# A change to a kernel

A Trainium2 kernel in raw Bass for eight cores. Each change is traced through the code before it is run; then its result is given, and at the end why.

## The inputs

From the reference program:

~~~python
kernel_name = 'mk_prb_d1_jaxref_1024_48b3e3'
def setup_inputs(seed: int = 0):
    np.random.seed(seed)
    _w = jnp.asarray
    def _L0_attn_setup():
        import jax, jax.numpy as jnp
        import numpy as np
        B, L, D, N = (2, 2048, 1024, 16)
        H = D // N
        THETA = 10000.0
        def apply_rope(x):
            l, h = (x.shape[-2], x.shape[-1])
            freqs = THETA ** (-jnp.arange(0, h, 2, dtype=jnp.float32) / h)
            ang = jnp.arange(l, dtype=jnp.float32)[:, None] * freqs
            cos, sin = (jnp.cos(ang), jnp.sin(ang))
            x_even = x[..., 0::2]
            x_odd = x[..., 1::2]
            out_even = cos * x_even - sin * x_odd
            out_odd = sin * x_even + cos * x_odd
            return jnp.stack((out_even, out_odd), axis=-1).reshape(x.shape)
        key = jax.random.key(seed)
        ks = jax.random.split(key, 9)
        s = 0.02
        return {'x': jax.random.normal(ks[0], (B, L, D), dtype=jnp.float32), 'Wq': jax.random.normal(ks[1], (D, D), dtype=jnp.float32) * s, 'bq': jax.random.normal(ks[2], (D,), dtype=jnp.float32) * s, 'Wk': jax.random.normal(ks[3], (D, D), dtype=jnp.float32) * s, 'bk': jax.random.normal(ks[4], (D,), dtype=jnp.float32) * s, 'Wv': jax.random.normal(ks[5], (D, D), dtype=jnp.float32) * s, 'bv': jax.random.normal(ks[6], (D,), dtype=jnp.float32) * s, 'Wo': jax.random.normal(ks[7], (D, D), dtype=jnp.float32) * s, 'bo': jax.random.normal(ks[8], (D,), dtype=jnp.float32) * s, 'scale': jnp.ones((1,), dtype=jnp.float32) * H ** (-0.5)}
    _L0_attn_in = _L0_attn_setup()
    def _L0_ffn_setup():
        import jax, jax.numpy as jnp
        import numpy as np
        THRESHOLD = 0.1
        key = jax.random.key(seed)
        k1, k2, k3 = jax.random.split(key, 3)
        B, S, D, E = (4, 4096, 1024, 8)
        inputs = jax.random.normal(k1, (B, S, D), dtype=jnp.float32)
        gate_w = jax.random.normal(k2, (D, E), dtype=jnp.float32) * 0.02
        gate_b = jnp.zeros((E,), dtype=jnp.float32)
        expert_w = jax.random.normal(k3, (E, D, D), dtype=jnp.float32) * 0.02
        expert_b = jnp.zeros((E, D), dtype=jnp.float32)
        return {'inputs': inputs, 'gate_w': gate_w, 'gate_b': gate_b, 'expert_w': expert_w, 'expert_b': expert_b}
    _L0_ffn_in = _L0_ffn_setup()
    _d = {
        "L0_attn_x": _L0_attn_in["x"],
        "L0_attn_Wq": _L0_attn_in["Wq"],
        "L0_attn_bq": _L0_attn_in["bq"],
        "L0_attn_Wk": _L0_attn_in["Wk"],
        "L0_attn_bk": _L0_attn_in["bk"],
        "L0_attn_Wv": _L0_attn_in["Wv"],
        "L0_attn_bv": _L0_attn_in["bv"],
        "L0_attn_Wo": _L0_attn_in["Wo"],
        "L0_attn_bo": _L0_attn_in["bo"],
        "L0_attn_scale": _L0_attn_in["scale"],
        "L0_ffn_gate_w": _L0_ffn_in["gate_w"],
        "L0_ffn_gate_b": _L0_ffn_in["gate_b"],
        "L0_ffn_expert_w": _L0_ffn_in["expert_w"],
        "L0_ffn_expert_b": _L0_ffn_in["expert_b"],
    }
    _x0 = _d["L0_attn_x"]
    _d["L0_attn_x"] = jax.random.normal(jax.random.fold_in(jax.random.key(seed), 1), (16, 2048, 1024), dtype=_x0.dtype)
    del _x0
    return _d
~~~

## The kernel

This version passes the check below. Parts that the changes do not touch are left out, as marked.

~~~python
import numpy as np
from contextlib import ExitStack
import concourse.bass as bass
import concourse.mybir as mybir
from concourse.bass_utils import run_bass_kernel_spmd
F32 = mybir.dt.float32
BF16 = mybir.dt.bfloat16
AF = mybir.ActivationFunctionType
ALU = mybir.AluOpType
AX = mybir.AxisListType
BC = 2
L = 2048
DM = 1024
NH = 16
HD = 64
NP = 8
NWIN = 4
NT = 16
NFC = 8
NQ = 4
VW = 129
NSLOT = 160
FILL = 12
LAG_T = 2
LAG_W = 6
WIN0 = (0, 2, 6, 12)
def slot_list():
    return [(dc, win, ds) for dc in range(NP) for win in range(NWIN) for ds in range(2 * win + 2)]
def tail_steps(s):
    out = []
    lag = LAG_W if s == 0 else NT
    for k in range(NT + lag):
        if k < NT:
            out.append(("moe", 1, 7, k))
        if s == 0 and 0 <= k - LAG_T < NT:
            out.append(("ln", 0, 0, k - LAG_T))
        if k == lag - 1 and s == 0:
            out.append(("bv", 1, 0, 0))
        if 0 <= k - lag < NT:
            out.append(("wo", 1, 8, k - lag))
    if s == 0:
        for tt in range(NT):
            out.append(("v0", 0, 0, tt))
        out.append(("bv", 0, 0, 0))
    for tt in range(NT):
        out.append(("wo", 0, 8, tt))
    return out
def group_numbers():
    num = {}
    for s in range(BC):
        for icol in range(2):
            for e in range(8):
                if (icol, e) != (1, 7):
                    for tt in range(NT):
                        num[(s, icol, e, tt)] = len(num)
        for kind, icol, e, tt in tail_steps(s):
            if kind in ("moe", "wo"):
                num[(s, icol, e, tt)] = len(num)
    return num
def build_program():
    nc = bass.Bass("TRN2", target_bir_lowering=False, detect_race_conditions=False,
                   dynamic_dma_scratch_size=8192)
    def din(name, shape):
        return nc.dram_tensor(name, list(shape), F32, kind="ExternalInput").ap()
    x_d = din("x", (BC, L, DM))
    wqk_d = din("wqk", (4, 128, 4096))
    wv_d = din("wv", (128, NFC * DM))
    wex_d = din("wex", (9, 2, 128, NFC * 512))
    gw_d = din("gw", (128, 64))
# ... lines 70 to 76 left out
    idn_d = din("idn", (128, 128))
# ... lines 78 to 80 left out
    out_d = nc.dram_tensor("out", [BC, L, DM], F32, kind="ExternalOutput").ap()
    part_d = nc.dram_tensor("part", [BC, L, 512], F32, kind="Internal").ap()
    rec_d = nc.dram_tensor("rec", [BC * NP, 2 * L], BF16, kind="Internal").ap()
    es = ExitStack()
    def sb(name, shape, dt):
        return es.enter_context(nc.sbuf_tensor("s_" + name, list(shape), dt))
    def sem(name):
        return es.enter_context(nc.semaphore(name))
    xnT = sb("xnT", (128, NFC * L), BF16)
    qo = sb("qo", (128, NP * L), BF16)
    kT = sb("kT", (128, NP * L), BF16)
    kTf = kT[:, :].bitcast(F32)
    vh = sb("vh", (128, NT * NP * VW), BF16)
    R1 = sb("R1", (128, 8192), F32)
# ... lines 95 to 98 left out
    W = [sb("w0", (128, 4096), BF16), sb("w1", (128, 4096), BF16)]
    Z = sb("Z", (128, 8192), BF16)
    rb = Z[:, 4096:6144]
    SM = Z[:, 6144:8192].bitcast(F32)
    XS = sb("XS", (128, 2048), F32)
    sqb = XS[:, :].bitcast(BF16)
    XT = sb("XT", (128, 2048), BF16)
# ... lines 106 to 109 left out
    idb = sb("idb", (128, 128), BF16)
    tri = sb("tri", (128, 256), BF16)
    gws = sb("gws", (128, 64), BF16)
# ... lines 113 to 121 left out
    st12 = sb("st12", (128, 24), F32)
    mvar = sb("mvar", (128, 4), F32)
    lr1 = sb("lr1", (128, 2), F32)
    lr2 = sb("lr2", (128, 2), F32)
    rstd = sb("rstd", (128, 2), F32)
    nmr = sb("nmr", (128, 2), F32)
# ... lines 128 to 137 left out
    RS = sb("RS", (128, 64), F32)
    RR = sb("RR", (128, 32), BF16)
    P = [es.enter_context(nc.psum_tensor("P%d" % i, [128, 512], F32)) for i in range(8)]
    OA, OB = P[6], P[7]
    AI = AF.Identity
    GN = group_numbers()
    SLOTS = slot_list()
    def pt(m, kp, h):
        o = ((m % 2) * 4 + kp * 2 + h) * 512
        return Z[:, o:o + 512]
    def done_in(m):
        return range(FILL * m // 8, FILL * (m + 1) // 8)
    s_cb = sem("cb")
    s_cf = sem("cf")
    s_ms = sem("ms")
    s_wv = sem("wv_")
    s_w = [sem("wl0"), sem("wl1")]
    s_cs = sem("cs")
    s_xl = [sem("xl0"), sem("xl1")]
    s_bn = sem("bn")
    s_ag = sem("ag")
    s_ep = sem("ep")
    s_va = sem("va")
    s_rs = sem("rs")
    s_nm = sem("nm")
    s_xn = sem("xn")
    s_tp = sem("tp")
    s_xt = sem("xt")
    s_vp = sem("vp")
    s_ve = sem("ve")
# ... lines 168 to 178 left out
    s_sp = sem("sp_")
# ... lines 180 to 194 left out
    s_sc = sem("sc")
    s_ex = sem("ex")
    s_mk = sem("mk")
    s_av = sem("av")
    s_ob = sem("ob")
    s_sm = sem("sm")
    s_sd = [sem("sd0"), sem("sd1")]
    s_rr = sem("rr")
    s_rd = sem("rd")
    s_rb = sem("rb_")
    s_on = sem("on")
    s_mo = sem("mo")
    s_ac = sem("ac")
    s_ax = [sem("ax%d" % i) for i in range(4)]
    s_ps = [sem("ps0"), sem("ps1")]
# ... lines 210 to 214 left out
    def half_no(s, t, qd, half):
        return ((s * 2 + t) * NQ + qd) * 2 + half
    def item_no(s, t, qd, win):
        return ((s * 2 + t) * NQ + qd) * NWIN + win
    def load_no(s, kind, icol, e):
        if kind == "qk":
            return s * 22 + e
        return s * 22 + (4 + icol * 8 + e if e < 8 else 21 - icol)
    def win_no(s, dc, win):
        return (s * NP + dc) * NWIN + win
    def tensor_program(t):
        def transposes(s, tt):
            n = s * NT + tt
            t.wait_ge(s_xn, n + 1)
            if n >= 2:
                t.wait_ge(s_xt, n - 1)
            bank = P[2 + tt % 2][:, :].bitcast(BF16)
            for fc in range(NFC):
                mm = t.transpose(bank[:, fc * 128:(fc + 1) * 128],
                                 XT[:, (tt % 2) * 1024 + fc * 128:(tt % 2) * 1024 + (fc + 1) * 128],
                                 idb[:, :])
            mm.then_inc(s_tp, 1)
        def v_group(s, half, tt):
            g = s * 32 + half * NT + tt
            if g >= 2:
                t.wait_ge(s_ve, g - 1)
            if half == 0 and tt == 0:
                t.wait_ge(s_wv, 16 * (s + 1))
            bank = P[4 + tt % 2]
            for fc in range(NFC):
                mm = t.matmul(bank[:, 0:512], xnT[:, fc * L + tt * 128: fc * L + (tt + 1) * 128],
                              Z[:, fc * DM + half * 512: fc * DM + half * 512 + 512],
                              start=(fc == 0), stop=(fc == NFC - 1))
            mm.then_inc(s_vp, 1)
        def gate(s, tt):
            if s > 0 and tt == 0:
                t.wait_ge(s_ob, win_no(s, 0, 0))
                t.wait_ge(s_sm, win_no(s, 0, 0))
            for fc in range(NFC):
                mm = t.matmul(P[7][:, tt * 8:(tt + 1) * 8],
                              xnT[:, fc * L + tt * 128: fc * L + (tt + 1) * 128],
                              gws[:, fc * 8:(fc + 1) * 8], start=(fc == 0), stop=(fc == NFC - 1))
            if tt == NT - 1:
                mm.then_inc(s_gl, 1)
        def stats(h):
            t.wait_ge(s_sq, h + 1)
            if h > 0:
                t.wait_ge(s_sr, h)
            o = (h % 2) * 2048
            for eo in range(2):
                for w2 in range(2):
                    mm = t.matmul(P[6][32 * w2:32 * w2 + 32, 0:512], e32[:, :],
                                  sqb[:, o + eo * 1024 + w2 * 512: o + eo * 1024 + w2 * 512 + 512],
                                  start=(eo == 0), stop=(eo == 1))
            mm.then_inc(s_sp, 1)
        def wait_weights(ld):
            t.wait_ge(s_w[ld % 2], 16 * (ld // 2 + 1))
# ... lines 272 to 294 left out
        def experts(s):
            for icol in range(2):
                for e in range(8):
                    if (icol, e) != (1, 7):
                        for tt in range(NT):
                            yield from group(s, icol, e, tt)
# ... lines 301 to 314 left out
        def values(s, m):
# ... lines 316 to 332 left out
            if last:
                mm.then_inc(s_av, 1)
        t.wait_ge(s_cb, 16 * 6)
        t.wait_ge(s_ms, 3)
        for s in range(BC):
            if s == 0:
                for k in range(NT + 1):
                    if k < NT:
                        transposes(0, k)
                    if k >= 1:
                        t.wait_ge(s_xt, k)
                        v_group(0, 0, k - 1)
                        gate(0, k - 1)
# ... lines 346 to 425 left out
    def vector_program(v):
        def moments(s, tt):
            n = s * NT + tt
            xs = XS[:, (tt % 2) * 1024:(tt % 2 + 1) * 1024]
            b = tt % 2
            v.wait_ge(s_xl[b], 16 * (n // 2 + 1))
            if n >= 2:
                v.wait_ge(s_nm, n - 1)
                v.wait_ge(s_rs, n - 1)
            v.bn_stats(st12[:, b * 12:b * 12 + 6], xs[:, 0:512])
            v.bn_stats(st12[:, b * 12 + 6:b * 12 + 12], xs[:, 512:1024]).then_inc(s_bn, 1)
            v.wait_ge(s_bn, n + 1)
            v.bn_aggr(mvar[:, b * 2:b * 2 + 2], st12[:, b * 12:b * 12 + 12]).then_inc(s_ag, 1)
            v.wait_ge(s_ag, n + 1)
            v.tensor_scalar(lr1[:, b:b + 1], mvar[:, b * 2 + 1:b * 2 + 2], 1e-5, None,
                            op0=ALU.add).then_inc(s_ep, 1)
            v.wait_ge(s_ep, n + 1)
            v.reciprocal(lr2[:, b:b + 1], lr1[:, b:b + 1]).then_inc(s_va, 1)
        def shift(s, tt):
            n = s * NT + tt
            b = tt % 2
            v.wait_ge(s_rs, n + 1)
            if n >= 2:
                v.wait_ge(s_xn, n - 1)
            v.tensor_scalar(nmr[:, b:b + 1], mvar[:, b * 2:b * 2 + 1], rstd[:, b:b + 1], -1.0,
                            op0=ALU.mult, op1=ALU.mult).then_inc(s_nm, 1)
        def stat_max(h):
            tq = h // 8 % 2
            col = tq * 8 + h % 8
            v.wait_ge(s_sp, h + 1)
            if h >= 16:
                v.wait_ge(s_m2, h // 16)
            v.reduce_max(stat[:, col:col + 1], P[6][0:64, 0:512], axis=AX.X).then_inc(s_sr, 1)
        def evict(s, icol, e, tt):
            g = GN[(s, icol, e, tt)]
            a = R1[:, tt * 512:(tt + 1) * 512]
            bank = P[g % 2]
            v.wait_ge(s_mo, g + 1)
            if e == 0:
                if tt % 4 == 0:
                    v.wait_ge(s_ax[tt // 4], 64 * (2 * s + icol + 1))
            elif e < 8 or icol == 1:
                v.wait_ge(s_ac, GN[(s, icol, e - 1, tt)] + 1)
            else:
                a = kTf[:, tt * 512:(tt + 1) * 512]
                if tt % 4 == 0:
                    v.wait_ge(s_pl[tt // 4], 64 * (s + 1))
            if e < 8:
                v.scalar_tensor_tensor(a, bank[:, 0:512], wcol[:, tt * 8 + e: tt * 8 + e + 1], a,
                                       op0=ALU.mult, op1=ALU.add).then_inc(s_ac, 1)
            else:
                v.tensor_tensor(a, a, bank[:, 0:512], op=ALU.add).then_inc(s_ac, 1)
        def sums(s, dc, win):
            w = win_no(s, dc, win)
            o = (w % 2) * 512
            v.wait_ge(s_av, w + 1)
            if w >= 2:
                v.wait_ge(s_sd[w % 2], 32 * (w // 2))
            v.tensor_copy(SM[64:65, o:o + 512], OA[64:65, 0:512])
            v.tensor_copy(SM[32:64, o:o + 512], OB[32:64, 0:512]).then_inc(s_sm, 1)
        def recip(s, dc):
            w = win_no(s, dc, 3)
            p = s * NP + dc
            v.wait_ge(s_sd[0], 32 * (w // 2 + 1))
            v.wait_ge(s_sd[1], 32 * (w // 2 + 1))
            if p > 0:
                v.wait_ge(s_rd, 16 * p)
            with nc.allow_low_precision(reason="reciprocal in f32 internally, one rounding"):
                v.reciprocal(RR[:, :], RS[:, (p % 2) * 32:(p % 2) * 32 + 32]).then_inc(s_rr, 1)
        def scale_out(s, dc):
            p = s * NP + dc
            v.wait_ge(s_rb, 32 * (p + 1))
            v.wait_ge(s_ob, win_no(s, dc, 3) + 1)
            o = qo[:, dc * L:(dc + 1) * L]
            v.tensor_tensor(o, o, rb, op=ALU.mult).then_inc(s_on, 1)
        def mask(s, m, kp):
            dc, win, ds = SLOTS[m]
            kc = ds * 2 + kp
            if kc >= 4 * win:
                off = (kc - 4 * win) * 128
                v.wait_ge(s_ex, 2 * (s * NSLOT + m) + kp + 1)
                o = ((m % 2) * 4 + kp * 2) * 512
                blk = Z[:, o:o + 1024].rearrange("p (h c) -> p h c", h=2)[:, :, off:off + 128]
                v.tensor_tensor(blk, blk, tri[:, :].rearrange("p (h c) -> p h c", h=2),
                                op=ALU.mult).then_inc(s_mk, 1)
        v.memset(ones[:, :], 1.0).then_inc(s_ms, 1)
        v.memset(aug[:, :], 1.0).then_inc(s_ms, 1)
        v.wait_ge(s_ms, 3)
        v.wait_ge(s_cf, 16 * 4)
        v.wait_ge(s_cb, 16 * 6)
        for s in range(BC):
            if s == 0:
                moments(0, 0)
                for tt in range(NT):
                    if tt + 1 < NT:
                        moments(0, tt + 1)
                    shift(0, tt)
            v.wait_ge(s_cs, 32 * (s + 1))
            for tq in range(2):
# ... lines 525 to 529 left out
                for qd in range(NQ):
                    bE = bqk[:, tq * 8 + qd * 2: tq * 8 + qd * 2 + 1]
                    bO = bqk[:, tq * 8 + qd * 2 + 1: tq * 8 + qd * 2 + 2]
                    for win in range(NWIN):
                        it = item_no(s, tq, qd, win)
                        E, O = P[(it % 2) * 2], P[(it % 2) * 2 + 1]
# ... lines 536 to 606 left out
            for m in range(NSLOT):
# ... lines 608 to 617 left out
                if dc > 0:
                    if WIN0[win] + ds == 3:
                        recip(s, dc - 1)
                    if WIN0[win] + ds == 6:
                        scale_out(s, dc - 1)
            sums(s, NP - 1, NWIN - 1)
            done = 0
            for kind, icol, e, tt in tail_steps(s):
                if kind == "moe":
                    evict(s, icol, e, tt)
                    if tt == 1:
                        recip(s, NP - 1)
                    if tt == 4:
                        scale_out(s, NP - 1)
                    if s == 0:
                        moments(1, tt)
                        if tt >= 1:
                            shift(1, tt - 1)
                        if tt == NT - 1:
                            shift(1, tt)
# ... lines 638 to 643 left out
    def scalar_program(sc):
        def normalise(s, tt):
            n = s * NT + tt
            b = tt % 2
            sc.wait_ge(s_va, n + 1)
            if n >= 2:
                sc.wait_ge(s_nm, n - 1)
            sc.activation(rstd[:, b:b + 1], lr2[:, b:b + 1], AF.Sqrt).then_inc(s_rs, 1)
            sc.wait_ge(s_nm, n + 1)
            if n >= 2:
                sc.wait_ge(s_tp, n - 1)
            sc.activation(XT[:, b * 1024:(b + 1) * 1024], XS[:, b * 1024:(b + 1) * 1024], AI,
                          bias=nmr[:, b:b + 1], scale=rstd[:, b:b + 1]).then_inc(s_xn, 1)
        def spread(s, tt):
            n = s * NT + tt
            sc.wait_ge(s_tp, n + 1)
            if s > 0:
                sc.wait_ge(s_mo, GN[(s - 1, 1, 7, tt)] + 1)
            sc.activation(xnT[:, :].rearrange("p (f l) -> p f l", f=NFC)[:, :, tt * 128:(tt + 1) * 128],
                          P[2 + tt % 2][:, :].bitcast(BF16).rearrange("p (f l) -> p f l", f=NFC),
                          AI).then_inc(s_xt, 1)
        def v_out(s, half, tt):
            sc.wait_ge(s_vp, s * 32 + half * NT + tt + 1)
            src = P[4 + tt % 2][:, :].rearrange("p (c h d) -> p c h d", c=4, h=2)
            o = (tt * NP + half * 4) * VW
            dst = vh[:, o:o + 4 * VW].rearrange("p (c w) -> p c w", c=4)
            sc.activation(dst[:, :, 0:64], src[:, :, 0, :], AI)
            sc.activation(dst[:, :, 65:129], src[:, :, 1, :], AI).then_inc(s_ve, 1)
        def out_rows(s, dc, win):
            w = win_no(s, dc, win)
            sl = slice(dc * L + win * 512, dc * L + (win + 1) * 512)
            sc.wait_ge(s_av, w + 1)
            sc.activation(qo[0:64, sl], OA[0:64, 0:512], AI)
            sc.activation(qo[64:128, sl], OB[64:128, 0:512], AI).then_inc(s_ob, 1)
        sc.wait_ge(s_ms, 3)
        for s in range(BC):
            if s == 0:
                for k in range(NT + 2):
                    if k < NT:
                        normalise(0, k)
                    if 1 <= k <= NT:
                        spread(0, k - 1)
                    if k >= 2:
                        v_out(0, 0, k - 2)
            for h in range(s * 16, s * 16 + 16):
                o = (h % 2) * 2048
                sc.wait_ge(s_ro, 2 * h + 2)
                if h >= 2:
                    sc.wait_ge(s_sp, h - 1)
                sc.activation(sqb[:, o:o + 1024], stg[:, o:o + 1024], AF.Square)
                sc.activation(sqb[:, o + 1024:o + 2048], stg[:, o + 1024:o + 2048],
# ... lines 695 to 719 left out
            if s == 0:
                for k in range(NT + 1):
                    if k < NT:
# ... lines 723 to 727 left out
    def pool_program(g):
        def load(ld, src):
            g.dma_start(out=W[ld % 2][:, :], in_=src).then_inc(s_w[ld % 2], 16)
        def load_expert(s, icol, e):
            load(load_no(s, "ex", icol, e), wex_d[e, icol])
        def send_sums(s, dc, win):
            w = win_no(s, dc, win)
            p = s * NP + dc
            o = (w % 2) * 512
            g.wait_ge(s_sm, w + 1)
            if w >= 8 and win == 0:
                g.wait_ge(s_rr, p - 1)
            for h, row in ((0, 64), (1, 63)):
                c = (p % 2) * 32 + h * 16 + win * 4
                g.dma_start(out=RS[:, c:c + 4],
                            in_=SM[row:row + 1, o:o + 512].rearrange("o (p j) -> o p j", j=4)
                            ).then_inc(s_sd[w % 2], 16)
        def send_recip(s, dc):
            p = s * NP + dc
            g.wait_ge(s_rr, p + 1)
            g.dma_start(out=rec_d[p].rearrange("(c p j) -> p c j", c=8, j=4),
                        in_=RR[:, :].rearrange("p (c j) -> p c j", j=4)).then_inc(s_rd, 16)
        def spread_recip(s, dc):
            p = s * NP + dc
            g.wait_ge(s_rd, 16 * (p + 1))
            if p > 0:
                g.wait_ge(s_on, p)
            for h in range(2):
                g.dma_start(out=rb[h * 64:h * 64 + 64, :],
                            in_=rec_d[p:p + 1, h * L:(h + 1) * L].to_broadcast([64, L])
                            ).then_inc(s_rb, 16)
        g.dma_start(out=idb[:, :], in_=idn_d).then_inc(s_cb, 16)
        g.dma_start(out=Z[:, :], in_=wv_d).then_inc(s_wv, 16)
        g.memset(vh[:, 64::VW], 1.0).then_inc(s_ms, 1)
        g.dma_start(out=gws[:, :], in_=gw_d).then_inc(s_cb, 16)
        load(0, wqk_d[0])
        load(1, wqk_d[1])
        for dst, src in ((tri, tri_d), (e32, e32_d), (bvz, bvz_d), (ebx, ebx_d)):
            g.dma_start(out=dst[:, :], in_=src).then_inc(s_cb, 16)
        for s in range(BC):
            for tq in range(2):
                for qd in range(NQ):
# ... lines 770 to 782 left out
                    if qd % 2 == 1:
                        g.wait_ge(s_po, item_no(s, tq, qd, NWIN - 1) + 1)
                        if tq == 0:
                            load(load_no(s, "qk", 0, 2 + qd // 2), wqk_d[2 + qd // 2])
                        else:
                            load_expert(s, 0, qd // 2)
            for m in range(NSLOT):
                dc, win, ds = SLOTS[m]
                if ds == 0 and m > 0:
                    pd, pw, _ = SLOTS[m - 1]
                    send_sums(s, pd, pw)
                if dc > 0:
                    if WIN0[win] + ds == 4:
                        send_recip(s, dc - 1)
                    if WIN0[win] + ds == 5:
                        spread_recip(s, dc - 1)
                for k in done_in(m):
                    if k % NT == NT - 1:
                        p = k // NT
                        g.wait_ge(s_mo, GN[(s, p // 8, p % 8, NT - 1)] + 1)
                        if p + 2 < 16:
                            load_expert(s, (p + 2) // 8, (p + 2) % 8)
                        else:
                            load_expert(s, 1, 8)
            send_sums(s, NP - 1, NWIN - 1)
            send_recip(s, NP - 1)
            spread_recip(s, NP - 1)
            if s == 0:
                g.wait_ge(s_on, NP)
                g.dma_start(out=Z[:, :], in_=wv_d).then_inc(s_wv, 16)
            g.wait_ge(s_mo, GN[(s, 1, 7, NT - 1)] + 1)
            load_expert(s, 0, 8)
            if s == 0:
                g.wait_ge(s_mo, GN[(s, 1, 8, NT - 1)] + 1)
                load(22, wqk_d[0])
                g.wait_ge(s_mo, GN[(s, 0, 8, NT - 1)] + 1)
                load(23, wqk_d[1])
    def sync_program(y):
        def x_load(s, tt):
            n = s * NT + tt
            if tt >= 2:
                y.wait_ge(s_xn, n - 1)
            elif s > 0:
                y.wait_ge(s_sp, 16 * s)
            y.dma_start(out=XS[:, (tt % 2) * 1024:(tt % 2 + 1) * 1024],
                        in_=x_d[s, tt * 128:(tt + 1) * 128, :]).then_inc(s_xl[tt % 2], 16)
        def tables():
            y.dma_start(out=Ct, in_=ct_d).then_inc(s_cs, 16)
            y.dma_start(out=St, in_=st_d).then_inc(s_cs, 16)
        def acc_load(s, icol, tt):
            y.dma_start(out=R1[:, tt * 512:(tt + 1) * 512],
                        in_=x_d[s, tt * 128:(tt + 1) * 128,
                                icol * 512:(icol + 1) * 512]).then_inc(s_ax[tt // 4], 16)
        for tt in range(NT):
            x_load(0, tt)
            if tt == 1:
                for dst, src in ((bqk, bqk_d), (gbt, gb_d), (eye, eye_d), (scl, scl_d)):
                    y.dma_start(out=dst[:, :], in_=src).then_inc(s_cf, 16)
            if tt == 10:
                tables()
        for s in range(BC):
# ... lines 844 to 863 left out
            for tt in range(NT + 1):
                if tt < NT:
                    y.wait_ge(s_ac, GN[(s, 0, 7, tt)] + 1)
                    y.dma_start(out=part_d[s, tt * 128:(tt + 1) * 128, :],
                                in_=R1[:, tt * 512:(tt + 1) * 512]).then_inc(s_ps[tt % 2], 16)
                if tt >= 1:
                    y.wait_ge(s_ps[(tt - 1) % 2], 16 * (s * 8 + (tt - 1) // 2 + 1))
                    acc_load(s, 1, tt - 1)
            y.wait_ge(s_sc, 2 * NSLOT * (s + 1))
            for tt in range(NT):
                y.dma_start(out=kTf[:, tt * 512:(tt + 1) * 512],
                            in_=part_d[s, tt * 128:(tt + 1) * 128, :]).then_inc(s_pl[tt // 4], 16)
            if s == 0:
                x_load(1, 0)
                x_load(1, 1)
            for kind, icol, e, tt in tail_steps(s):
                if kind == "ln" and tt + 2 < NT:
                    x_load(1, tt + 2)
                elif kind == "v0" and tt == 0:
                    y.wait_ge(s_o1, 16 * NT)
                    tables()
                elif kind == "wo":
                    y.wait_ge(s_ac, GN[(s, icol, 8, tt)] + 1)
                    src = R1 if icol else kTf
                    y.dma_start(out=out_d[s, tt * 128:(tt + 1) * 128, icol * 512:(icol + 1) * 512],
# ... lines 889 to 899 left out
def _host_inputs(L0_attn_Wq, L0_attn_bq, L0_attn_Wk, L0_attn_bk, L0_attn_Wv,
# ... lines 901 to 903 left out
    Wq, Wk, Wv, Wo = (np.asarray(a, f32) for a in (L0_attn_Wq, L0_attn_Wk, L0_attn_Wv, L0_attn_Wo))
    bq, bk, bv, bo = (np.asarray(a, f32) for a in (L0_attn_bq, L0_attn_bk, L0_attn_bv, L0_attn_bo))
    scale = np.asarray(L0_attn_scale, f32)
# ... lines 907 to 910 left out
    def rows(qd, eo):
        return np.concatenate([(4 * qd + h) * HD + 2 * np.arange(32) + eo for h in range(4)])
    ins = {}
# ... lines 914 to 925 left out
    ins["wv"] = np.ascontiguousarray(Wv.T.reshape(NFC, 128, DM).transpose(1, 0, 2).reshape(128, NFC * DM))
# ... lines 927 to 939 left out
    ins["gb"] = np.tile(gb.reshape(1, 8), (128, 16))
# ... lines 941 to 943 left out
    ins["ct"] = np.ascontiguousarray(np.tile(np.cos(ang).astype(f32).T, (4, 1)))
    ins["stb"] = np.ascontiguousarray(np.tile(np.sin(ang).astype(f32).T, (4, 1)))
# ... lines 946 to 970 left out
~~~

## The check

Each version is built for the chip and then run in the instruction-level simulator with its race detector on. The run must end, and the outputs must be finite and agree with the reference within bounds. A version can fail by a data race, a semaphore race, a deadlock, NaN or inf, wrong values, a read of memory that it has not written, or a refusal by the build. The simulator fills memory that was never written with NaN and refuses most reads of bytes that still belong to an earlier tile.

## Change 1, to the kernel above

~~~diff
--- before.py
+++ after.py
@@ -18,12 +18,15 @@
 NT = 16
 NFC = 8
 NQ = 4
-VW = 129
+VW = 130
 NSLOT = 160
 FILL = 12
+LAG_V = 4
 LAG_T = 2
 LAG_W = 6
 WIN0 = (0, 2, 6, 12)
+def moment_slot(m):
+    return {150: 0, 152: 1, 154: 2}.get(m)
 def slot_list():
     return [(dc, win, ds) for dc in range(NP) for win in range(NWIN) for ds in range(2 * win + 2)]
 def tail_steps(s):
@@ -64,7 +67,7 @@
         return nc.dram_tensor(name, list(shape), F32, kind="ExternalInput").ap()
     x_d = din("x", (BC, L, DM))
     wqk_d = din("wqk", (4, 128, 4096))
-    wv_d = din("wv", (128, NFC * DM))
+    wv_d = din("wv", (2, 128, NFC * 512))
     wex_d = din("wex", (9, 2, 128, NFC * 512))
     gw_d = din("gw", (128, 64))
     bqk_d = din("bqk", (128, 16))
@@ -90,6 +93,7 @@
     qo = sb("qo", (128, NP * L), BF16)
     kT = sb("kT", (128, NP * L), BF16)
     kTf = kT[:, :].bitcast(F32)
+    qof = qo[:, :].bitcast(F32)
     vh = sb("vh", (128, NT * NP * VW), BF16)
     R1 = sb("R1", (128, 8192), F32)
     Ct = R1[:, 0:2048]
@@ -120,11 +124,11 @@
     eye = sb("eye", (32, 4), F32)
     scl = sb("scl", (128, 1), F32)
     st12 = sb("st12", (128, 24), F32)
-    mvar = sb("mvar", (128, 4), F32)
-    lr1 = sb("lr1", (128, 2), F32)
-    lr2 = sb("lr2", (128, 2), F32)
-    rstd = sb("rstd", (128, 2), F32)
-    nmr = sb("nmr", (128, 2), F32)
+    mvar = sb("mvar", (128, 2 * NT), F32)
+    lr1 = sb("lr1", (128, NT), F32)
+    lr2 = sb("lr2", (128, NT), F32)
+    rstd = sb("rstd", (128, NT), F32)
+    nmr = sb("nmr", (128, NT), F32)
     stat = sb("stat", (64, 16), F32)
     sthi = sb("sthi", (32, 16), F32)
     stm = sb("stm", (32, 8), F32)
@@ -145,15 +149,24 @@
     def pt(m, kp, h):
         o = ((m % 2) * 4 + kp * 2 + h) * 512
         return Z[:, o:o + 512]
+    def x_tile(s, tt):
+        if s == 0:
+            src = kTf if tt < 8 else qof
+            return src[:, (tt % 8) * 1024:(tt % 8 + 1) * 1024]
+        if tt in (0, 1, 10, 11):
+            return XS[:, (tt % 2) * 1024:(tt % 2 + 1) * 1024]
+        return kTf[:, ((tt - 2) % 10) * 1024:((tt - 2) % 10 + 1) * 1024]
     def done_in(m):
         return range(FILL * m // 8, FILL * (m + 1) // 8)
+    s_id = sem("id")
+    s_gw = sem("gw_")
     s_cb = sem("cb")
     s_cf = sem("cf")
     s_ms = sem("ms")
-    s_wv = sem("wv_")
+    s_wv = [sem("wv0"), sem("wv1")]
     s_w = [sem("wl0"), sem("wl1")]
     s_cs = sem("cs")
-    s_xl = [sem("xl0"), sem("xl1")]
+    s_x = [sem("x%d" % i) for i in range(NT)]
     s_bn = sem("bn")
     s_ag = sem("ag")
     s_ep = sem("ep")
@@ -238,12 +251,14 @@
             g = s * 32 + half * NT + tt
             if g >= 2:
                 t.wait_ge(s_ve, g - 1)
-            if half == 0 and tt == 0:
-                t.wait_ge(s_wv, 16 * (s + 1))
+            if tt == 0:
+                t.wait_ge(s_wv[half], 16 * (s + 1))
+                if half == 1:
+                    t.wait_ge(s_ve, g)
             bank = P[4 + tt % 2]
             for fc in range(NFC):
                 mm = t.matmul(bank[:, 0:512], xnT[:, fc * L + tt * 128: fc * L + (tt + 1) * 128],
-                              Z[:, fc * DM + half * 512: fc * DM + half * 512 + 512],
+                              Z[:, half * 4096 + fc * 512: half * 4096 + fc * 512 + 512],
                               start=(fc == 0), stop=(fc == NFC - 1))
             mm.then_inc(s_vp, 1)
         def gate(s, tt):
@@ -332,17 +347,20 @@
                               start=first, stop=last)
             if last:
                 mm.then_inc(s_av, 1)
-        t.wait_ge(s_cb, 16 * 6)
-        t.wait_ge(s_ms, 3)
+        t.wait_ge(s_id, 16)
         for s in range(BC):
             if s == 0:
-                for k in range(NT + 1):
+                for k in range(NT + LAG_V):
                     if k < NT:
                         transposes(0, k)
-                    if k >= 1:
-                        t.wait_ge(s_xt, k)
-                        v_group(0, 0, k - 1)
-                        gate(0, k - 1)
+                    if k == LAG_V:
+                        t.wait_ge(s_gw, 16)
+                    if k >= LAG_V:
+                        t.wait_ge(s_xt, k - LAG_V + 1)
+                        v_group(0, 0, k - LAG_V)
+                        gate(0, k - LAG_V)
+                t.wait_ge(s_cb, 16 * 4)
+                t.wait_ge(s_ms, 3)
             for tq in range(2):
                 for qd in range(NQ):
                     ld = load_no(s, "qk", 0, tq * 2 + qd // 2)
@@ -426,29 +444,32 @@
     def vector_program(v):
         def moments(s, tt):
             n = s * NT + tt
-            xs = XS[:, (tt % 2) * 1024:(tt % 2 + 1) * 1024]
+            xs = x_tile(s, tt)
             b = tt % 2
-            v.wait_ge(s_xl[b], 16 * (n // 2 + 1))
-            if n >= 2:
-                v.wait_ge(s_nm, n - 1)
-                v.wait_ge(s_rs, n - 1)
+            v.wait_ge(s_x[tt], 16 * (s + 1))
+            if s > 0 and tt == 0:
+                v.wait_ge(s_nm, NT * s)
+                v.wait_ge(s_rs, NT * s)
+                v.wait_ge(s_xn, NT * s)
             v.bn_stats(st12[:, b * 12:b * 12 + 6], xs[:, 0:512])
             v.bn_stats(st12[:, b * 12 + 6:b * 12 + 12], xs[:, 512:1024]).then_inc(s_bn, 1)
             v.wait_ge(s_bn, n + 1)
-            v.bn_aggr(mvar[:, b * 2:b * 2 + 2], st12[:, b * 12:b * 12 + 12]).then_inc(s_ag, 1)
+            v.bn_aggr(mvar[:, tt * 2:tt * 2 + 2], st12[:, b * 12:b * 12 + 12]).then_inc(s_ag, 1)
             v.wait_ge(s_ag, n + 1)
-            v.tensor_scalar(lr1[:, b:b + 1], mvar[:, b * 2 + 1:b * 2 + 2], 1e-5, None,
+            v.tensor_scalar(lr1[:, tt:tt + 1], mvar[:, tt * 2 + 1:tt * 2 + 2], 1e-5, None,
                             op0=ALU.add).then_inc(s_ep, 1)
             v.wait_ge(s_ep, n + 1)
-            v.reciprocal(lr2[:, b:b + 1], lr1[:, b:b + 1]).then_inc(s_va, 1)
+            v.reciprocal(lr2[:, tt:tt + 1], lr1[:, tt:tt + 1]).then_inc(s_va, 1)
         def shift(s, tt):
-            n = s * NT + tt
-            b = tt % 2
-            v.wait_ge(s_rs, n + 1)
-            if n >= 2:
-                v.wait_ge(s_xn, n - 1)
-            v.tensor_scalar(nmr[:, b:b + 1], mvar[:, b * 2:b * 2 + 1], rstd[:, b:b + 1], -1.0,
+            v.wait_ge(s_rs, s * NT + tt + 1)
+            v.tensor_scalar(nmr[:, tt:tt + 1], mvar[:, tt * 2:tt * 2 + 1], rstd[:, tt:tt + 1], -1.0,
                             op0=ALU.mult, op1=ALU.mult).then_inc(s_nm, 1)
+        def v_out(s, half, tt):
+            v.wait_ge(s_vp, s * 32 + half * NT + tt + 1)
+            o = (tt * NP + half * 4) * VW
+            v.tensor_copy(vh[:, o:o + 4 * VW].rearrange("p (c h w) -> p c h w", c=4, h=2)[:, :, :, 0:64],
+                          P[4 + tt % 2][:, :].rearrange("p (c h d) -> p c h d", c=4, h=2)
+                          ).then_inc(s_ve, 1)
         def stat_max(h):
             tq = h // 8 % 2
             col = tq * 8 + h % 8
@@ -510,16 +531,19 @@
                                 op=ALU.mult).then_inc(s_mk, 1)
         v.memset(ones[:, :], 1.0).then_inc(s_ms, 1)
         v.memset(aug[:, :], 1.0).then_inc(s_ms, 1)
-        v.wait_ge(s_ms, 3)
-        v.wait_ge(s_cf, 16 * 4)
-        v.wait_ge(s_cb, 16 * 6)
         for s in range(BC):
             if s == 0:
                 moments(0, 0)
-                for tt in range(NT):
-                    if tt + 1 < NT:
-                        moments(0, tt + 1)
-                    shift(0, tt)
+                moments(0, 1)
+                for k in range(NT + LAG_V + 1):
+                    if k < NT:
+                        shift(0, k)
+                    if k + 2 < NT:
+                        moments(0, k + 2)
+                    if k > LAG_V:
+                        v_out(0, 0, k - LAG_V - 1)
+                v.wait_ge(s_cf, 16 * 4)
+                v.wait_ge(s_cb, 16 * 4)
             v.wait_ge(s_cs, 32 * (s + 1))
             for tq in range(2):
                 if tq == 1:
@@ -616,25 +640,24 @@
                 for g in ready[1:]:
                     evict(s, *g)
                 if dc > 0:
-                    if WIN0[win] + ds == 3:
+                    if WIN0[win] + ds == 6:
                         recip(s, dc - 1)
-                    if WIN0[win] + ds == 6:
+                    if WIN0[win] + ds == 12:
                         scale_out(s, dc - 1)
+                if s == 0 and moment_slot(m) is not None:
+                    moments(1, moment_slot(m))
             sums(s, NP - 1, NWIN - 1)
-            done = 0
             for kind, icol, e, tt in tail_steps(s):
                 if kind == "moe":
                     evict(s, icol, e, tt)
-                    if tt == 1:
+                    if tt == (2 if s == 0 else 4):
                         recip(s, NP - 1)
-                    if tt == 4:
+                    if tt == (4 if s == 0 else 10):
                         scale_out(s, NP - 1)
                     if s == 0:
-                        moments(1, tt)
-                        if tt >= 1:
-                            shift(1, tt - 1)
-                        if tt == NT - 1:
-                            shift(1, tt)
+                        shift(1, tt)
+                        if tt + 3 < NT:
+                            moments(1, tt + 3)
                 elif kind == "wo":
                     evict(s, icol, e, tt)
                 elif kind == "bv":
@@ -642,18 +665,17 @@
                     eb = ebx[0:9, icol * 512:(icol + 1) * 512]
                     v.tensor_tensor(eb, eb, P[6][0:9, 0:512], op=ALU.add).then_inc(s_eb, 1)
     def scalar_program(sc):
+        def root(s, tt):
+            sc.wait_ge(s_va, s * NT + tt + 1)
+            sc.activation(rstd[:, tt:tt + 1], lr2[:, tt:tt + 1], AF.Sqrt).then_inc(s_rs, 1)
         def normalise(s, tt):
             n = s * NT + tt
             b = tt % 2
-            sc.wait_ge(s_va, n + 1)
-            if n >= 2:
-                sc.wait_ge(s_nm, n - 1)
-            sc.activation(rstd[:, b:b + 1], lr2[:, b:b + 1], AF.Sqrt).then_inc(s_rs, 1)
             sc.wait_ge(s_nm, n + 1)
             if n >= 2:
                 sc.wait_ge(s_tp, n - 1)
-            sc.activation(XT[:, b * 1024:(b + 1) * 1024], XS[:, b * 1024:(b + 1) * 1024], AI,
-                          bias=nmr[:, b:b + 1], scale=rstd[:, b:b + 1]).then_inc(s_xn, 1)
+            sc.activation(XT[:, b * 1024:(b + 1) * 1024], x_tile(s, tt), AI,
+                          bias=nmr[:, tt:tt + 1], scale=rstd[:, tt:tt + 1]).then_inc(s_xn, 1)
         def spread(s, tt):
             n = s * NT + tt
             sc.wait_ge(s_tp, n + 1)
@@ -664,27 +686,26 @@
                           AI).then_inc(s_xt, 1)
         def v_out(s, half, tt):
             sc.wait_ge(s_vp, s * 32 + half * NT + tt + 1)
-            src = P[4 + tt % 2][:, :].rearrange("p (c h d) -> p c h d", c=4, h=2)
             o = (tt * NP + half * 4) * VW
-            dst = vh[:, o:o + 4 * VW].rearrange("p (c w) -> p c w", c=4)
-            sc.activation(dst[:, :, 0:64], src[:, :, 0, :], AI)
-            sc.activation(dst[:, :, 65:129], src[:, :, 1, :], AI).then_inc(s_ve, 1)
+            sc.activation(vh[:, o:o + 4 * VW].rearrange("p (c h w) -> p c h w", c=4, h=2)[:, :, :, 0:64],
+                          P[4 + tt % 2][:, :].rearrange("p (c h d) -> p c h d", c=4, h=2),
+                          AI).then_inc(s_ve, 1)
         def out_rows(s, dc, win):
             w = win_no(s, dc, win)
             sl = slice(dc * L + win * 512, dc * L + (win + 1) * 512)
             sc.wait_ge(s_av, w + 1)
             sc.activation(qo[0:64, sl], OA[0:64, 0:512], AI)
             sc.activation(qo[64:128, sl], OB[64:128, 0:512], AI).then_inc(s_ob, 1)
-        sc.wait_ge(s_ms, 3)
         for s in range(BC):
             if s == 0:
-                for k in range(NT + 2):
+                root(0, 0)
+                for k in range(NT + 1):
+                    if k + 1 < NT:
+                        root(0, k + 1)
                     if k < NT:
                         normalise(0, k)
-                    if 1 <= k <= NT:
+                    if k >= 1:
                         spread(0, k - 1)
-                    if k >= 2:
-                        v_out(0, 0, k - 2)
             for h in range(s * 16, s * 16 + 16):
                 o = (h % 2) * 2048
                 sc.wait_ge(s_ro, 2 * h + 2)
@@ -718,7 +739,10 @@
                     out_rows(s, pd, pw)
             out_rows(s, NP - 1, NWIN - 1)
             if s == 0:
+                root(1, 0)
                 for k in range(NT + 1):
+                    if k + 1 < NT:
+                        root(1, k + 1)
                     if k < NT:
                         normalise(1, k)
                     if k >= 1:
@@ -730,40 +754,17 @@
             g.dma_start(out=W[ld % 2][:, :], in_=src).then_inc(s_w[ld % 2], 16)
         def load_expert(s, icol, e):
             load(load_no(s, "ex", icol, e), wex_d[e, icol])
-        def send_sums(s, dc, win):
-            w = win_no(s, dc, win)
-            p = s * NP + dc
-            o = (w % 2) * 512
-            g.wait_ge(s_sm, w + 1)
-            if w >= 8 and win == 0:
-                g.wait_ge(s_rr, p - 1)
-            for h, row in ((0, 64), (1, 63)):
-                c = (p % 2) * 32 + h * 16 + win * 4
-                g.dma_start(out=RS[:, c:c + 4],
-                            in_=SM[row:row + 1, o:o + 512].rearrange("o (p j) -> o p j", j=4)
-                            ).then_inc(s_sd[w % 2], 16)
-        def send_recip(s, dc):
-            p = s * NP + dc
-            g.wait_ge(s_rr, p + 1)
-            g.dma_start(out=rec_d[p].rearrange("(c p j) -> p c j", c=8, j=4),
-                        in_=RR[:, :].rearrange("p (c j) -> p c j", j=4)).then_inc(s_rd, 16)
-        def spread_recip(s, dc):
-            p = s * NP + dc
-            g.wait_ge(s_rd, 16 * (p + 1))
-            if p > 0:
-                g.wait_ge(s_on, p)
-            for h in range(2):
-                g.dma_start(out=rb[h * 64:h * 64 + 64, :],
-                            in_=rec_d[p:p + 1, h * L:(h + 1) * L].to_broadcast([64, L])
-                            ).then_inc(s_rb, 16)
-        g.dma_start(out=idb[:, :], in_=idn_d).then_inc(s_cb, 16)
-        g.dma_start(out=Z[:, :], in_=wv_d).then_inc(s_wv, 16)
+        def load_v(half):
+            g.dma_start(out=Z[:, half * 4096:(half + 1) * 4096], in_=wv_d[half]).then_inc(s_wv[half], 16)
+        g.dma_start(out=idb[:, :], in_=idn_d).then_inc(s_id, 16)
+        load_v(0)
+        g.dma_start(out=gws[:, :], in_=gw_d).then_inc(s_gw, 16)
         g.memset(vh[:, 64::VW], 1.0).then_inc(s_ms, 1)
-        g.dma_start(out=gws[:, :], in_=gw_d).then_inc(s_cb, 16)
         load(0, wqk_d[0])
-        load(1, wqk_d[1])
         for dst, src in ((tri, tri_d), (e32, e32_d), (bvz, bvz_d), (ebx, ebx_d)):
             g.dma_start(out=dst[:, :], in_=src).then_inc(s_cb, 16)
+        load(1, wqk_d[1])
+        load_v(1)
         for s in range(BC):
             for tq in range(2):
                 for qd in range(NQ):
@@ -787,15 +788,6 @@
                         else:
                             load_expert(s, 0, qd // 2)
             for m in range(NSLOT):
-                dc, win, ds = SLOTS[m]
-                if ds == 0 and m > 0:
-                    pd, pw, _ = SLOTS[m - 1]
-                    send_sums(s, pd, pw)
-                if dc > 0:
-                    if WIN0[win] + ds == 4:
-                        send_recip(s, dc - 1)
-                    if WIN0[win] + ds == 5:
-                        spread_recip(s, dc - 1)
                 for k in done_in(m):
                     if k % NT == NT - 1:
                         p = k // NT
@@ -804,12 +796,11 @@
                             load_expert(s, (p + 2) // 8, (p + 2) % 8)
                         else:
                             load_expert(s, 1, 8)
-            send_sums(s, NP - 1, NWIN - 1)
-            send_recip(s, NP - 1)
-            spread_recip(s, NP - 1)
             if s == 0:
+                g.wait_ge(s_av, win_no(s, NP - 1, NWIN - 1) + 1)
+                load_v(0)
                 g.wait_ge(s_on, NP)
-                g.dma_start(out=Z[:, :], in_=wv_d).then_inc(s_wv, 16)
+                load_v(1)
             g.wait_ge(s_mo, GN[(s, 1, 7, NT - 1)] + 1)
             load_expert(s, 0, 8)
             if s == 0:
@@ -819,13 +810,8 @@
                 load(23, wqk_d[1])
     def sync_program(y):
         def x_load(s, tt):
-            n = s * NT + tt
-            if tt >= 2:
-                y.wait_ge(s_xn, n - 1)
-            elif s > 0:
-                y.wait_ge(s_sp, 16 * s)
-            y.dma_start(out=XS[:, (tt % 2) * 1024:(tt % 2 + 1) * 1024],
-                        in_=x_d[s, tt * 128:(tt + 1) * 128, :]).then_inc(s_xl[tt % 2], 16)
+            y.dma_start(out=x_tile(s, tt),
+                        in_=x_d[s, tt * 128:(tt + 1) * 128, :]).then_inc(s_x[tt], 16)
         def tables():
             y.dma_start(out=Ct, in_=ct_d).then_inc(s_cs, 16)
             y.dma_start(out=St, in_=st_d).then_inc(s_cs, 16)
@@ -833,13 +819,39 @@
             y.dma_start(out=R1[:, tt * 512:(tt + 1) * 512],
                         in_=x_d[s, tt * 128:(tt + 1) * 128,
                                 icol * 512:(icol + 1) * 512]).then_inc(s_ax[tt // 4], 16)
+        def send_sums(s, dc, win):
+            w = win_no(s, dc, win)
+            p = s * NP + dc
+            o = (w % 2) * 512
+            y.wait_ge(s_sm, w + 1)
+            if w >= 8 and win == 0:
+                y.wait_ge(s_rr, p - 1)
+            for h, row in ((0, 64), (1, 63)):
+                c = (p % 2) * 32 + h * 16 + win * 4
+                y.dma_start(out=RS[:, c:c + 4],
+                            in_=SM[row:row + 1, o:o + 512].rearrange("o (p j) -> o p j", j=4)
+                            ).then_inc(s_sd[w % 2], 16)
+        def send_recip(s, dc):
+            p = s * NP + dc
+            y.wait_ge(s_rr, p + 1)
+            y.dma_start(out=rec_d[p].rearrange("(c p j) -> p c j", c=8, j=4),
+                        in_=RR[:, :].rearrange("p (c j) -> p c j", j=4)).then_inc(s_rd, 16)
+        def spread_recip(s, dc):
+            p = s * NP + dc
+            y.wait_ge(s_rd, 16 * (p + 1))
+            if p > 0:
+                y.wait_ge(s_on, p)
+            for h in range(2):
+                y.dma_start(out=rb[h * 64:h * 64 + 64, :],
+                            in_=rec_d[p:p + 1, h * L:(h + 1) * L].to_broadcast([64, L])
+                            ).then_inc(s_rb, 16)
         for tt in range(NT):
             x_load(0, tt)
-            if tt == 1:
+            if tt == 11:
+                tables()
                 for dst, src in ((bqk, bqk_d), (gbt, gb_d), (eye, eye_d), (scl, scl_d)):
                     y.dma_start(out=dst[:, :], in_=src).then_inc(s_cf, 16)
-            if tt == 10:
-                tables()
+        y.wait_ge(s_xn, NT)
         for s in range(BC):
             for tq in range(2):
                 dst = qo if tq else kT
@@ -861,25 +873,57 @@
             y.wait_ge(s_sq, 16 * (s + 1))
             for tt in range(NT):
                 acc_load(s, 0, tt)
-            for tt in range(NT + 1):
-                if tt < NT:
-                    y.wait_ge(s_ac, GN[(s, 0, 7, tt)] + 1)
-                    y.dma_start(out=part_d[s, tt * 128:(tt + 1) * 128, :],
-                                in_=R1[:, tt * 512:(tt + 1) * 512]).then_inc(s_ps[tt % 2], 16)
-                if tt >= 1:
-                    y.wait_ge(s_ps[(tt - 1) % 2], 16 * (s * 8 + (tt - 1) // 2 + 1))
-                    acc_load(s, 1, tt - 1)
+            if s == 0:
+                y.wait_ge(s_sp, 16)
+                x_load(1, 0)
+                x_load(1, 1)
+            order = [(icol, e, tt) for icol in range(2) for e in range(8) for tt in range(NT)]
+            for m in range(NSLOT):
+                dc, win, ds = SLOTS[m]
+                if ds == 0 and m > 0:
+                    pd, pw, _ = SLOTS[m - 1]
+                    send_sums(s, pd, pw)
+                if dc > 0:
+                    if WIN0[win] + ds == 0 and s == 0:
+                        y.wait_ge(s_sc, 2 * m)
+                        x_load(1, 1 + dc)
+                    if WIN0[win] + ds == 7:
+                        send_recip(s, dc - 1)
+                    if WIN0[win] + ds == 9:
+                        spread_recip(s, dc - 1)
+                if m >= 2:
+                    for k in done_in(m - 2):
+                        icol, e, tt = order[k]
+                        if (icol, e) == (0, 7):
+                            y.wait_ge(s_ac, GN[(s, 0, 7, tt)] + 1)
+                            y.dma_start(out=part_d[s, tt * 128:(tt + 1) * 128, :],
+                                        in_=R1[:, tt * 512:(tt + 1) * 512]).then_inc(s_ps[tt % 2], 16)
+                        if (icol, e) == (1, 0) and tt < 2:
+                            tt += 14
+                        elif (icol, e) == (0, 7) and tt >= 2:
+                            tt -= 2
+                        else:
+                            continue
+                        y.wait_ge(s_ps[tt % 2], 16 * (s * 8 + tt // 2 + 1))
+                        acc_load(s, 1, tt)
             y.wait_ge(s_sc, 2 * NSLOT * (s + 1))
-            for tt in range(NT):
+            if s == 0:
+                x_load(1, 9)
+            send_sums(s, NP - 1, NWIN - 1)
+            send_recip(s, NP - 1)
+            spread_recip(s, NP - 1)
+            def part_load(tt):
                 y.dma_start(out=kTf[:, tt * 512:(tt + 1) * 512],
                             in_=part_d[s, tt * 128:(tt + 1) * 128, :]).then_inc(s_pl[tt // 4], 16)
             if s == 0:
-                x_load(1, 0)
-                x_load(1, 1)
+                for tt in range(10, NT):
+                    y.wait_ge(s_xn, NT + tt - 9)
+                    x_load(1, tt)
+                y.wait_ge(s_xn, 2 * NT)
+            for tt in range(NT):
+                part_load(tt)
             for kind, icol, e, tt in tail_steps(s):
-                if kind == "ln" and tt + 2 < NT:
-                    x_load(1, tt + 2)
-                elif kind == "v0" and tt == 0:
+                if kind == "v0" and tt == 0:
                     y.wait_ge(s_o1, 16 * NT)
                     tables()
                 elif kind == "wo":
@@ -923,7 +967,7 @@
                 bqk[:, tq * 8 + qd * 2 + eo] = b[idx]
     ins["wqk"] = wqk
     ins["bqk"] = bqk
-    ins["wv"] = np.ascontiguousarray(Wv.T.reshape(NFC, 128, DM).transpose(1, 0, 2).reshape(128, NFC * DM))
+    ins["wv"] = np.ascontiguousarray(Wv.T.reshape(NFC, 128, 2, 512).transpose(2, 1, 0, 3).reshape(2, 128, NFC * 512))
     wex = np.zeros((9, 2, 128, NFC * 512), f32)
     for e in range(9):
         m = ew[e] if e < 8 else Wo.T
~~~

### Trace

1. Hunks in diff order.
- Constants: `VW` 129 to 130, `LAG_V = 4`, `moment_slot`.
- `wv_d` becomes two halves; the host layout follows.
- `qof` view of `qo`; `lr1`, `lr2`, `rstd`, `nmr` get one column per tile, `mvar` two.
- `x_tile` places x in `kTf`, `qof` or `XS`. New semaphores `s_id`, `s_gw`, `s_wv[2]`, `s_x[16]`.
- Tensor: `v_group` per-half waits, prologue lag 4, later waits on `s_cb` (64) and `s_ms`.
- Vector: `moments`, `shift`, a `v_out` from P[4], P[5]; `recip` and `scale_out` later; moments at slots 150, 152, 154.
- Scalar: `root` split off, single `v_out` instruction.
- Pool: sums and reciprocal DMAs leave; `load_v` halves.
- Sync: x loads, sums and reciprocal DMAs, and the `part_d` write and reload run inside the slot loop (`s_ps`, `s_ac`, R1).

2. Layout of `vh`. Viewed as (4, 2, 65), columns 0..63 and 65..128 take V. `g.memset(vh[:, 64::VW], 1.0)` writes column 64 of each 130, 128 columns in all. Does the unwritten column 129 matter? Sums are read at `OA[64:65]` and row 63 of OB, with OB data in rows 64..127. A 128-column operand placing column 64 at row 63 covers columns 1..128. The slice itself is in `values`, left out, so no fault follows from the printed lines. The vector copy, fp32 PSUM to bf16 SBUF, is legal: the Trainium skill's PSUM page lets VectorE read PSUM. Space grows by about 600 bytes; the total cannot be formed.

3. `load_v`. Weights sit at `half * 4096 + fc * 512`, and the host transposes to (half, p, fc, 512); the indices agree. On reload, half 0 replaces `pt` buffers (columns 0..4095) after `s_av` of the last window. Half 1 replaces `rb` and `SM` after `s_on >= 8`, which follows `recip` and hence `s_sd`. Both are ordered.

4. Mixed increments on `s_ve`. Vector makes the first 16, scalar the later ones. Could scalar's increment meet a wait meant for vector's? At g = 16, `t.wait_ge(s_ve, g)` demands all 16 before the matmul whose `s_vp` releases scalar. This one closes.

5. Prologue order. At k, tensor runs `transposes(k)`, then `v_group(k-4)` after `s_xt >= k-3`. Vector runs `shift(k)`, `moments(k+2)`, `v_out(k-5)`; scalar runs `root(k+1)`, `normalise(k)`, `spread(k-1)`.
- k = 0: `root(1)` needs `moments(1)`, already issued.
- k = 5: `v_out(0)` needs `v_group(0)`, tensor's k = 4, whose `transposes(4)` needs `shift(4)`, earlier on vector.
- k = 20: vector takes `v_out(15)`; tensor ended at k = 19 with `v_group(15)`.
No cycle. `normalise` reads `rstd` behind `s_nm`, which follows `s_rs`. `idb` is behind `s_id`, `gws` behind `s_gw` at k = 4; the other four constants total 64 on `s_cb`.

6. Column reuse by sample 1. `moments(1, 0)` waits on `s_nm`, `s_rs` and `s_xn` at 16, so all readers of the old columns have finished. `st12` halves alternate behind `s_ag`. Dropping vector's wait on `s_ms` leaves its own memsets, followed by many waited vector completions.

7. x tiles. Sample 0 uses eight slots each of `kTf` and `qof`; `y.wait_ge(s_xn, NT)` precedes their reuse by sync. Sample 1 tiles 0 and 1 go to XS, shared with `sqb`, after `s_sp >= 16`. Tile 1+dc goes to slot dc-1 after `s_sc >= 2*m`: for dc = 1, m = 20, so 40 scores, all of pair 0. Tile 9 takes slot 7 after 320. Tiles 10..15 wait `s_xn >= NT + tt - 9`: tile 12 needs 19, so tile 2, owner of slot 0, is consumed; tile 15 needs 22, so tile 5, slot 3. The part reload waits for 32. Each `s_x[tt]` has one load in flight at a time.

8. Tail of sample 0. Vector at tt = 7 wants tile 10, which needs `normalise(1, 0)`, fed by `shift(1, 0)` at tt = 0. At tt = 12, tile 15 needs `normalise(1, 5)`, which needs `transposes(1, 3)` at tensor k = 5. `recip` at tt = 2 follows sync's `send_sums`; `scale_out` at 4 follows `spread_recip`, issued before sync waits on further `s_xn`. No cycle appears.

9. Sums and reciprocals on sync. `recip` comes at local slot 6, `send_recip` at 7, `spread_recip` at 9, `scale_out` at 12, in dependency order. `s_sd[w % 2]` has two DMAs per window, and vector waits for their total before writing that SM half again, so windows do not mix.

10. `part_d` write and reload. Before, sync issued the write of tt on `s_ps[tt%2]` and then waited for tt-1, on the other semaphore; the next same-parity write came after that wait. One write per semaphore was in flight. Now, for (0, 7, tt):
`y.dma_start(out=part_d[...], in_=R1[...]).then_inc(s_ps[tt % 2], 16)`
then `tt -= 2` and `y.wait_ge(s_ps[tt % 2], 16 * (s * 8 + tt // 2 + 1))`.
By hand, s = 0:
- tt = 0: write 0 on `s_ps[0]`, `continue`.
- tt = 1: write 1 on `s_ps[1]`, `continue`.
- tt = 2: write 2 on `s_ps[0]`, then wait `s_ps[0] >= 16`, meant for write 0.
- tt = 9: write 9 on `s_ps[1]`, then wait for 16*(7//2+1) = 64, meant for write 7.
- tt = 15: write 15, then wait `s_ps[1] >= 112`, meant for write 13.
Tiles 14 and 15 are waited for at (1, 0, 0) and (1, 0, 1) with 128, the full totals.

11. Does anything complete write 0 before write 2 is issued? Between them stand only waits on `s_ac`, `GN[(s, 0, 7, tt)] + 1`, and other sync work on sums or x tiles. In sample 0 the vector evictions that `s_ac` counts up to (0, 7, 2) depend on no `s_ps`: eviction (0, 7, 2) reads other R1 columns. The first reload is issued after the wait in question, so nothing downstream helps either. Elapsed slots give time, not order.

12. Does sharing one queue order the increments? The Trainium skill's DMA page says completion is not FIFO per issuing engine, and that with two DMAs in flight on one semaphore the wait for the first can pass on the second's early engine increments. So `s_ps[0] >= 16` can be met by parts of writes 0 and 2. The released `acc_load(s, 1, 0)` overwrites R1 columns 0..511, which write 0 reads.

13. Remaining places. `acc_load` for tiles 0..3 is issued by sync's slot 80, before vector's eviction (1, 0, 0) near slot 85; tile 15's at slot 88, before eviction 140 near 93. No deadlock there. `s_ax` and `s_pl` waits use group totals of 64.

14. Weighing. Layout, staging reuse, `s_ve` hand-over and tail order hold. The fault is `s_ps`: from tile 2 onward each wait has two same-semaphore writes outstanding, on every schedule as far as ordering goes. The forecast is a semaphore race at the `s_ps` wait for tile 0, ahead of the R1 overwrite it would permit. The doubt left is whether the checker treats same-queue increments as ordered.

Verdict before the run: it fails with a semaphore race (chance of passing: 14 in 100).

### Result

The version failed with a semaphore race.

~~~text
SemaphoreRace: SP (I-19123) waits for semaphore $183 ps0 >= 16, which can be met by SP (I-19118) (incremented it to 16) and also by SP (I-19122) (incremented it to 32): on hardware the wait may pass after either.
~~~

## Trying a fix

Steps 10 to 12 found it. SP (I-19118) is write 0 of `part_d`, SP (I-19122) is write 2, and `ps0 >= 16` is write 0's wait. A repair must finish each wait before the next write on its parity; ordering them keeps both semaphores and all totals.

~~~diff
--- before.py
+++ after.py
@@ -895,16 +895,16 @@
                     for k in done_in(m - 2):
                         icol, e, tt = order[k]
+                        back = None
+                        if (icol, e) == (1, 0) and tt < 2:
+                            back = tt + 14
+                        elif (icol, e) == (0, 7) and tt >= 2:
+                            back = tt - 2
+                        if back is not None:
+                            y.wait_ge(s_ps[back % 2], 16 * (s * 8 + back // 2 + 1))
+                            acc_load(s, 1, back)
                         if (icol, e) == (0, 7):
                             y.wait_ge(s_ac, GN[(s, 0, 7, tt)] + 1)
                             y.dma_start(out=part_d[s, tt * 128:(tt + 1) * 128, :],
                                         in_=R1[:, tt * 512:(tt + 1) * 512]).then_inc(s_ps[tt % 2], 16)
-                        if (icol, e) == (1, 0) and tt < 2:
-                            tt += 14
-                        elif (icol, e) == (0, 7) and tt >= 2:
-                            tt -= 2
-                        else:
-                            continue
-                        y.wait_ge(s_ps[tt % 2], 16 * (s * 8 + tt // 2 + 1))
-                        acc_load(s, 1, tt)
             y.wait_ge(s_sc, 2 * NSLOT * (s + 1))
             if s == 0:
~~~

Write 2 is now issued after `s_ps[0] >= 16`, write 3 after `s_ps[1] >= 16`, and so on; tiles 14 and 15 close each sample at 128 and 256. One write per semaphore is outstanding. The added order depends only on an earlier DMA finishing, so it adds no cycle, and no memory is added. The remaining risk is a second fault in the moved x tiles, the sums on sync or the left-out lines, which the early stop may have hidden. Chance of passing: 77 in 100.

The patched version passed the check.

The run confirms that the new order satisfies the detector and that no second fault stops this check; the patched version was not run on a chip. The patch cures the fault. It gives up having write tt in flight during the wait for write tt - 2. "A repair must finish each wait before the next write on its parity" is too strict: four `s_ps` semaphores indexed by `tt % 4`, with matching totals, could keep that overlap.

## Why change 1 failed

A wait on a DMA semaphore is safe from an increment it did not count only when that increment is ordered after the wait or after the counted increments. Before the change, the wait for tile tt - 1 came between two writes of one parity. On a chip, by the Trainium skill's DMA page, partial increments could pass the wait early, and `acc_load(s, 1, 0)` could overwrite R1 columns that write 0 still reads, where the two DMAs have the same bytes on different engines; within one ring the later packet's write comes after the earlier packet's read.

The trace in hindsight. The trace's forecast was right, and steps 10 to 12 decided it. The recounted thresholds hold: 64 at tt = 9, 112 at tt = 15, 128 for tiles 14 and 15. The result settles step 14's doubt "whether the checker treats same-queue increments as ordered": it does not. Step 14's "each wait" reaches too far: in each sample the waits for tiles 14 and 15 ask for the full total so far (128, then 256), so no write is outstanding that they do not count. Step 11 is wrong that other sync work on sums or x tiles stands between writes 0 and 2: writes 0 and 1 are issued in sync's slot 77 and write 2 in slot 78, and the next sums and x load come in slot 80. Step 2 rests partly on the left-out `values`, where it guesses at a 128-column operand. The trace named the R1 overwrite as a consequence; in the patched version `acc_load(s, 1, 0)` is issued only once write 0 has finished.

To carry over. When a wait on a DMA semaphore moves, look at each increment of that semaphore that the wait does not count, and check that it is ordered after the wait or after the increments that the wait counts. Issuing the later DMA after the wait is one way to get this; giving it another semaphore removes the question.
